# A change to a kernel

A Trainium2 kernel in raw Bass. Each change is traced through the code before it is run; then its result is given, and at the end why.

## The inputs

The reference program's inputs, by name, type and shape:

~~~text
L0_attn_x: float32 [2, 1024, 128]
L0_attn_q_w: float32 [128, 128]
L0_attn_q_b: float32 [128]
L0_attn_k_w: float32 [128, 128]
L0_attn_k_b: float32 [128]
L0_attn_v_w: float32 [128, 128]
L0_attn_v_b: float32 [128]
L0_attn_out_w: float32 [128, 128]
L0_attn_out_b: float32 [128]
L0_attn_proj: float32 [32, 8]
L0_attn_gamma: float32 [128]
L0_attn_beta: float32 [128]
L0_ffn_norm_w: float32 [128]
L0_ffn_wq: float32 [128, 2048]
L0_ffn_keys: float32 [8, 32, 2, 128]
L0_ffn_expert_down: float32 [1024, 128]
L0_ffn_expert_up: float32 [1024, 128]
L1_attn_Wq: float32 [128, 128]
L1_attn_Wk: float32 [128, 128]
L1_attn_Wv: float32 [128, 128]
L1_attn_Wo: float32 [128, 128]
L1_ffn_gate_w: float32 [15, 128]
L1_ffn_fc1_w: float32 [15, 256, 128]
L1_ffn_fc1_b: float32 [15, 256]
L1_ffn_geglu_mult: float32 [15, 128]
L1_ffn_fc2_w: float32 [15, 128, 128]
L1_ffn_fc2_b: float32 [15, 128]
L1_ffn_s_fc1_w: float32 [512, 128]
L1_ffn_s_fc1_b: float32 [512]
L1_ffn_s_geglu_mult: float32 [256]
L1_ffn_s_fc2_w: float32 [128, 256]
L1_ffn_s_fc2_b: float32 [128]
L2_attn_Wq: float32 [2, 128, 128]
L2_attn_Wk: float32 [128, 128]
L2_attn_Wv: float32 [128, 128]
L2_attn_Wo: float32 [128, 256]
L2_ffn_router_weight: float32 [32, 128]
L2_ffn_e_score_bias: float32 [32]
L2_ffn_gate_up_proj: float32 [32, 128, 128]
L2_ffn_down_proj: float32 [32, 128, 64]
L2_ffn_shared_gate_w: float32 [128, 128]
L2_ffn_shared_up_w: float32 [128, 128]
L2_ffn_shared_down_w: float32 [128, 128]
L3_attn_Wq: float32 [128, 1024]
L3_attn_Wk: float32 [128, 1024]
L3_attn_Wv: float32 [128, 1024]
L3_attn_Wg: float32 [128, 1024]
L3_attn_Wa: float32 [128, 16]
L3_attn_ba: float32 [16]
L3_attn_Wo: float32 [1024, 128]
L3_attn_gn_w: float32 [1024]
L3_attn_gn_b: float32 [1024]
L3_ffn_w_gate: float32 [352, 128]
L3_ffn_w_up: float32 [352, 128]
L3_ffn_w_down: float32 [128, 352]
~~~

## The kernel

This version passes the check below. Parts that the changes do not touch are left out, as marked.

~~~python
from contextlib import ExitStack
from itertools import zip_longest
import numpy as np
import concourse.bass as bass
from concourse import mybir
FP32 = mybir.dt.float32
FP32R = mybir.dt.float32r
BF16 = mybir.dt.bfloat16
I32 = mybir.dt.int32
ALU = mybir.AluOpType
ACT = mybir.ActivationFunctionType
AX = mybir.AxisListType
P = 128
B = 2
T = 1024
NT = B * T // P
CT = T // P
GT = 4
NG = NT // GT
LN_EPS = 1e-5
BIG = 1e30
# ... lines 22 to 28 stand in the diff
    unit_gated unit_product unit_weighted unit_rounded unit_hidden unit_down unit_down_out unit_turned unit_added
""", """
    fv_tile fv_qk fv_biased fv_squared fv_v fv_v_out fv_maps fv_features fv_scores fv_masked fv_sums
    fv_sums_out fv_k_tok fv_k_tok_out fv_state fv_state_new fv_sums_tok fv_attn fv_attn_t fv_attn_t_out
    fv_out fv_res fv_var fv_std fv_biased_x
""", """
    po_tile po_qkv po_qkv_out po_attn po_attn_t po_attn_t_out po_out po_added
""", """
    ro_x_in ro_proj ro_turned ro_v ro_v_out ro_scores ro_max ro_exp ro_probs_t ro_probs_t_low ro_probs_t_high
    ro_sum ro_norm ro_out_t ro_out_t_copied ro_out ro_added
""", """
    f4_x_rounded f4_x_t f4_x_copied f4_tiles f4_products f4_gated f4_h f4_h_up f4_h_rounded f4_h_t f4_h_t_out
    f4_out f4_added
""", """
    dg_x_high dg_logits dg_abs dg_soft dg_alpha dg_cum dg_diff
    dh_weights dh_decays dh_proj dh_half dh_qk dh_spread dh_v dh_v_out dh_decayed_v dh_query_cum
    dh_query_exp dh_scaled dh_k_tok dh_k_tok_out dh_scores dh_exponents dh_exp dh_weighted dh_state dh_states
    dh_o dh_o_out
    do_moments do_means do_var do_std do_wg do_gates_ps do_gates do_gated do_out do_added
""")
# ... lines 49 to 59 left out
        self.sem = sem
        self.base = 1
    def at(self, n):
        return self.base + n
    def passed(self, n):
        self.base += n
class Core:
    def __init__(self, nc, ctx):
        self.nc, self.ctx = nc, ctx
# ... lines 69 to 84 left out
        self.ones = self.keep("ones", [P, P])
        self.ones_row = self.ones[0:1, :]
# ... lines 87 to 90 left out
    def scratch(self, ctx, name, shape, dt=FP32):
        self.names += 1
        return ctx.enter_context(self.nc.sbuf_tensor(f"{name}_{self.names}", shape, dt))
    def counter(self, name):
        return self.counters[name]
def constants(k, x_dram, load=None):
    nc = k.nc
    x_in = k.counter("x_in")
    x_in.base = 0
    with nc.Block() as block:
# ... lines 101 to 117 left out
        def _(pool):
            nc.gpsimd.memset(k.ones[:], 1.0)
            nc.gpsimd.drain()
            nc.gpsimd.affine_select(k.ident[:], k.ones[:], pattern=[[1, P]], base=0, channel_multiplier=-1,
                                    compare_op=ALU.is_equal, fill=0.0)
            nc.gpsimd.affine_select(k.causal[:], k.ones[:], pattern=[[1, P]], base=0, channel_multiplier=-1,
                                    compare_op=ALU.is_ge, fill=0.0)
# ... lines 125 to 133 left out
def norm(k, rms_eps=None, load=None, turn=True):
    nc = k.nc
    var_ready, std_ready, affine = k.counter("norm_var_ready"), k.counter("norm_std_ready"), k.counter("norm_affine")
    xn_ready_act = k.counter("xn_ready_act")
    xn_ready, transposed, copied = k.counter("xn_ready"), k.counter("xn_transposed"), k.counter("xnT_copied")
    roots = 1 if rms_eps is None else 2
    ACT_TILE = GT - 1
    with ExitStack() as ctx:
# ... lines 142 to 190 left out
        def _(act):
# ... lines 192 to 197 left out
                                     scale=rstd[:, t:t + 1]).then_inc(xn_ready_act.sem, 1)
            for g in range(NG if turn else 0):
                act.wait_ge(transposed.sem, transposed.at(g + 1))
                nc.scalar.copy(k.xnT[:, g * 512:(g + 1) * 512], k.bank[g][:]).then_inc(copied.sem, 1)
    var_ready.passed(roots)
    std_ready.passed(roots)
    affine.passed(1)
    xn_ready.passed(NT - NG)
    xn_ready_act.passed(NG)
    transposed.passed(NG * turn)
    copied.passed(NG * turn)
PK_H, PK_K, PK_TOP = 8, 32, 16
PK_E = PK_K * PK_K
RMS_EPS = 1e-5
NEG = -3.0e38
PK_BEST = 8
PK_RECTS = []
_at = 2 * PK_K
for _i0, _i1, _j0, _j1 in ((1, 2, 1, 8), (2, 4, 1, 5), (4, 8, 1, 3)):
    PK_RECTS.append((_i0, _i1, _j0, _j1, _at))
# ... lines 218 to 224 stand in the diff
        self.simw = k.scratch(ctx, "pk_simw", [P, 2 * PK_H * PK_K])
        self.down = k.scratch(ctx, "pk_down", [P, PK_E])
        self.up = k.scratch(ctx, "pk_up", [P, PK_E // P, P])
        self.pick = k.scratch(ctx, "pk_pick", [P, PK_K, PK_K], FP32R)
        loaded, folded, scaled = k.counter("loaded"), k.counter("pk_folded"), k.counter("pk_scaled")
        with ExitStack() as inner:
            wq = k.scratch(inner, "pk_wq", [P, 2 * PK_H, P])
            keys = k.scratch(inner, "pk_keys", [P, 2 * PK_H, PK_K])
            nw = k.scratch(inner, "pk_norm_w", [P, 1])
            def load(sp):
                sp.dma_start(wq[:], wqT.rearrange("(h c) d -> c h d", c=P)).then_inc(loaded.sem, 16)
                sp.dma_start(keys[:], keysT).then_inc(loaded.sem, 16)
                sp.dma_start(nw[:], norm_w).then_inc(loaded.sem, 16)
                sp.dma_start(self.down[:], downT).then_inc(loaded.sem, 16)
                sp.dma_start(self.up[:], up.rearrange("(c p) d -> p c d", p=P)).then_inc(loaded.sem, 16)
            constants(k, x_dram, load)
            block = inner.enter_context(nc.Block())
            @block.gpsimd
            def _(pool):
# ... lines 244 to 247 left out
            @block.tensor
            def _(pe):
                pe.wait_ge(loaded.sem, loaded.at(80))
                for h in range(2 * PK_H):
                    ins = nc.tensor.matmul(k.bank[0][:, h * PK_K:(h + 1) * PK_K], wq[:, h, :], keys[:, h, :],
                                           start=True, stop=True)
                ins.then_inc(folded.sem, 1)
            @block.vector
            def _(dve):
                dve.wait_ge(loaded.sem, loaded.at(80))
                nc.vector.tensor_scalar(self.down[:], self.down[:], nw[:, 0:1], None, ALU.mult)
                dve.wait_ge(folded.sem, folded.at(1))
                nc.vector.tensor_scalar(self.simw[:], k.bank[0][:], nw[:, 0:1], None,
                                        ALU.mult).then_inc(scaled.sem, 1)
        loaded.passed(80)
        folded.passed(1)
        scaled.passed(1)
def product_key_ffn(k, pk, load=None):
    nc = k.nc
# ... lines 267 to 275 stand in the diff
    with ExitStack() as ctx:
        xt = k.scratch(ctx, "pk_xt", [P, 2, P])
        sims2 = k.scratch(ctx, "pk_sims", [P, 2, PK_H, 2, PK_K])
        parts = k.scratch(ctx, "pk_sim_parts", [P, PK_H, 2, 2 * PK_K], FP32R)
        both = k.scratch(ctx, "pk_sim_both", [P, 2, PK_H, P], FP32R)
        best = k.scratch(ctx, "pk_best", [P, PK_H, 2, PK_BEST])
        not_best = k.scratch(ctx, "pk_not_best", [P, PK_H, PK_K])
        cand = k.scratch(ctx, "pk_cand", [P, PK_H, PK_CAND])
# ... lines 284 to 290 stand in the diff
        weights = k.scratch(ctx, "pk_weights", [P, PK_E])
        halved = k.scratch(ctx, "pk_halved", [P, NT, P])
        block = ctx.enter_context(nc.Block())
# ... lines 294 to 299 stand in the diff
                if since(i, 2):
                    pool.wait_ge(hidden.sem, hidden.at(2 * i - 2))
                nc.gpsimd.tensor_copy(xt[:, odd, :], k.xnT[:, bass.ts(i, P)]).then_inc(tile_in.sem, 1)
            def split_low(i, odd):
                pool.wait_ge(sim_high.sem, sim_high.at(i + 1))
                nc.gpsimd.tensor_tensor(parts[:, :, 1, :], sims2[:, odd].rearrange("p h a k -> p h (a k)"),
                                        parts[:, :, 0, :].bitcast(FP32), ALU.subtract).then_inc(sim_low.sem, 1)
            def add_candidates(i, odd):
                sims = sims2[:, odd]
                pool.wait_ge(best_ready.sem, best_ready.at(i + 1))
                nc.gpsimd.tensor_tensor(cand[:, :, 0:PK_K], sims[:, :, 0, :],
                                        best[:, :, 1, 0:1].to_broadcast([P, PK_H, PK_K]), ALU.add)
                nc.gpsimd.tensor_tensor(cand[:, :, PK_K:2 * PK_K], sims[:, :, 1, :],
                                        best[:, :, 0, 0:1].to_broadcast([P, PK_H, PK_K]), ALU.add)
                for i0, i1, j0, j1, at in PK_RECTS:
                    m, n = i1 - i0, j1 - j0
                    nc.gpsimd.tensor_tensor(
                        cand[:, :, at:at + m * n].rearrange("p h (i j) -> p h i j", i=m),
                        best[:, :, 0, i0:i1].unsqueeze(3).to_broadcast([P, PK_H, m, n]),
                        best[:, :, 1, j0:j1].unsqueeze(2).to_broadcast([P, PK_H, m, n]), ALU.add)
                nc.gpsimd.drain()
                pool.wait_ge(second.sem, second.at(i + 1))
# ... lines 322 to 330 stand in the diff
                pool.wait_ge(product.sem, product.at(i))
                nc.gpsimd.tensor_tensor(weights[:], added_sb[:], gelus[:, odd, :], ALU.mult).then_inc(weighted.sem, 1)
            def period(i, odd, first=False, last=False, ahead=True):
                if not last:
                    add_candidates(i + 1, 1 - odd)
                pair(i, 0)
                if not first:
                    weight(i - 1, 1 - odd)
# ... lines 339 to 345 stand in the diff
            take(1, 1)
            split_low(0, 0)
            add_candidates(0, 0)
            split_low(1, 1)
            period(0, 0, first=True)
            with pool.Fori(0, NT // 2 - 2) as j:
                for i, odd in ((2 * j + 1, 1), (2 * j + 2, 0)):
                    period(i, odd)
            period(NT - 3, 1)
            period(NT - 2, 0, ahead=False)
            period(NT - 1, 1, last=True, ahead=False)
            weight(NT - 1, 1)
        @block.tensor
        def _(pe):
            def project(i, odd):
                pe.wait_ge(tile_in.sem, tile_in.at(i + 1))
                if since(i, 2):
                    pe.wait_ge(gelu.sem, gelu.at(2 * i - 2))
                nc.tensor.matmul(high_ps, xt[:, odd, :], pk.simw[:], start=True, stop=True).then_inc(sim.sem, 1)
            def turn(i, e):
# ... lines 366 to 368 left out
                elif since(i, 2):
                    pe.wait_ge(product_out.sem, product_out.at(i - 2))
                for j in range(HEADS):
                    ins = nc.tensor.transpose(to[:, j * P:(j + 1) * P],
                                              parts[:, HEADS * e + j, :, :].rearrange("p s k -> p (s k)").bitcast(FP32),
                                              k.ident[:])
                ins.then_inc(sim_t.sem, 1)
            def hide(i, odd, e):
                to = (low_ps, high_ps)[e]
                if e == 0 and since(i, 2):
                    pe.wait_ge(product_out.sem, product_out.at(i - 1))
                pe.wait_ge(sim_t_out.sem, sim_t_out.at(2 * NT if isinstance(i, int) and i == NT - 1 else 2 * i + 4))
                for c in range(NCH // 2):
                    at = e * HALF + c * P
                    ins = nc.tensor.matmul(to[:, c * P:(c + 1) * P], pk.down[:, at:at + P], xt[:, odd, :], start=True,
                                           stop=True)
                ins.then_inc(hidden.sem, 1)
            def sum_halves(i, odd, h):
                n = PK_H * i + h
# ... lines 388 to 395 stand in the diff
                                           start=True, stop=True)
                ins.then_inc(sums.sem, 1)
            def combine(h, first=False, last=False):
                for j in range(NCH):
                    ins = nc.tensor.matmul(comb_ps[j // 4][:, (j % 4) * P:(j % 4 + 1) * P],
                                           chosen[:, h, j * P:(j + 1) * P], k.ident[:],
                                           start=(first and j % 4 == 0), stop=last, is_transpose=True,
# ... lines 403 to 414 stand in the diff
                    pe.wait_ge(weighted.sem, weighted.at(i + 1))
                    pe.wait_ge(gelu.sem, gelu.at(2 * NT if isinstance(i, int) and i == NT - 1 else 2 * i + 3))
                for c in chunks:
                    ins = nc.tensor.matmul(low_ps[:, 0:P], weights[:, c * P:(c + 1) * P], pk.up[:, c, :],
                                           start=(c == 0), stop=(c == NCH - 1))
                if NCH - 1 in chunks:
                    ins.then_inc(product.sem, 1)
            def period(i, odd, first=False, last=False, ahead=True):
                for h in range(PK_H):
                    if h + 2 < PK_H:
                        sum_halves(i, odd, h + 2)
                    elif not last:
# ... lines 427 to 433 stand in the diff
                        if not first:
                            combine_head(i - 1, PK_H - 1)
                        if not last:
                            turn(i + 1, 1)
                    if h == 2:
                        hide(i, odd, 0)
                    if h == 3:
                        hide(i, odd, 1)
                    if h == 4:
                        combine_pair(i, 0)
                    if h == 5:
                        if not first:
                            multiply(i - 1, (0, 1))
# ... lines 447 to 453 stand in the diff
                        combine_pair(i, 1)
                        if not first:
                            multiply(i - 1, (5, 6, 7))
            project(0, 0)
            turn(0, 0)
            turn(0, 1)
            pe.wait_ge(sim_t_out.sem, sim_t_out.at(1))
            project(1, 1)
            sum_halves(0, 0, 0)
            sum_halves(0, 0, 1)
            period(0, 0, first=True)
            with pe.Fori(0, NT // 2 - 2) as j:
                for i, odd in ((2 * j + 1, 1), (2 * j + 2, 0)):
                    period(i, odd)
# ... lines 468 to 474 stand in the diff
        def _(act):
            def read_sims(i, odd):
                act.wait_ge(sim.sem, sim.at(i + 1))
                nc.scalar.copy(sims2[:, odd].rearrange("p h a k -> p (h a k)"), high_ps).then_inc(sim_out.sem, 1)
                nc.scalar.copy(parts[:, :, 0, :], high_ps.rearrange("p (h n) -> p h n", h=PK_H)).then_inc(sim_high.sem, 1)
            def read_turned(i, odd, e):
                act.wait_ge(sim_t.sem, sim_t.at(2 * i + e + 1))
                nc.scalar.copy(both[:, odd, HEADS * e:HEADS * (e + 1), :].rearrange("p h n -> p (h n)"),
                               (high_ps, low_ps)[e]).then_inc(sim_t_out.sem, 1)
            def read_hidden(i, odd, e):
                act.wait_ge(hidden.sem, hidden.at(2 * i + e + 1))
                nc.scalar.activation(gelus[:, odd, half_of(e)], (low_ps, high_ps)[e], ACT.Gelu).then_inc(gelu.sem, 1)
# ... lines 487 to 496 stand in the diff
            def read_product(i):
                act.wait_ge(product.sem, product.at(i + 1))
                nc.scalar.mul(halved[:, i, :], low_ps[:, 0:P], 0.5).then_inc(product_out.sem, 1)
            def period(i, odd, first=False, second_tile=False, last=False, ahead=True):
                for h in range(PK_H):
                    if h + 2 < PK_H:
                        read_sums(i, h + 2)
                    elif not last:
                        read_sums(i + 1, h + 2 - PK_H)
                    if h == 0 and not first and not second_tile:
                        read_product(i - 2)
                    if h == 0 and not last:
                        read_turned(i + 1, 1 - odd, 0)
                    if h == 1:
                        if not last:
                            read_turned(i + 1, 1 - odd, 1)
                        if not first:
                            read_added(i - 1)
                    if h == 3:
# ... lines 516 to 519 left out
                        read_sims(i + 2, odd)
            read_sims(0, 0)
            read_turned(0, 0, 0)
            read_turned(0, 0, 1)
            read_sims(1, 1)
            read_sums(0, 0)
            read_sums(0, 1)
            period(0, 0, first=True)
            period(1, 1, second_tile=True)
            with act.Fori(0, NT // 2 - 2) as j:
                for i, odd in ((2 * j + 2, 0), (2 * j + 3, 1)):
                    period(i, odd)
            period(NT - 2, 0, ahead=False)
            period(NT - 1, 1, last=True, ahead=False)
            read_product(NT - 2)
            read_added(NT - 1)
            read_product(NT - 1)
        @block.vector
        def _(dve):
            LOWER, UPPER = range(HEADS), range(HEADS, PK_H)
# ... lines 540 to 546 stand in the diff
                if PK_H - 1 in heads:
                    ins.then_inc(best_ready.sem, 1)
            def find_not_best(i, odd):
                nc.vector.drain()
                nc.vector.tensor_tensor(not_best[:], sims2[:, odd, :, 1, :],
                                        best[:, :, 1, 0:1].to_broadcast([P, PK_H, PK_K]),
                                        ALU.not_equal).then_inc(second.sem, 1)
            def find_top(i, heads):
                if 0 in heads:
                    dve.wait_ge(cand_ready.sem, cand_ready.at(i + 1))
                    nc.vector.memset(top[:, 0, 8:16], 0.0)
                for h in heads:
                    nc.vector.max(top[:, h, 0:8], cand[:, h, :])
                nc.vector.drain()
            def leave_top_out(heads):
                for h in heads:
                    nc.vector.match_replace(cand_rest[:, h, :], top[:, h, 0:8], cand[:, h, :], NEG)
            def find_rest(odd):
                nc.vector.drain()
# ... lines 566 to 578 stand in the diff
                                               sums_sb[:, b, :].rearrange("p (e n) -> p e n", e=2),
# ... lines 580 to 586 stand in the diff
                        find_best(i + 1, 1 - odd, LOWER)
                    if h == 1:
                        find_best(i + 1, 1 - odd, UPPER)
                        find_not_best(i + 1, 1 - odd)
                    if h == 3:
                        find_top(i + 1, LOWER)
                    if h == 4:
                        find_top(i + 1, UPPER)
                    if h == 5:
                        leave_top_out(LOWER)
                    if h == 6:
                        leave_top_out(UPPER)
                    if h == 7:
                        find_rest(1 - odd)
            find_best(0, 0, LOWER)
            find_best(0, 0, UPPER)
            find_not_best(0, 0)
            find_top(0, range(PK_H))
            leave_top_out(LOWER)
            leave_top_out(UPPER)
            find_rest(0)
            period(0, 0)
            with dve.Fori(0, NT // 2 - 1) as j:
                for i, odd in ((2 * j + 1, 1), (2 * j + 2, 0)):
                    period(i, odd)
            period(NT - 1, 1, last=True)
            dve.wait_ge(product_out.sem, product_out.at(NT))
            nc.vector.tensor_tensor(k.x[:], k.x[:], halved[:], ALU.add)
# ... lines 615 to 624 stand in the diff
class Experts:
    def __init__(self, tag, experts, top, halves, shared_units, func, biased):
        self.tag, self.experts, self.top, self.halves = tag, experts, top, halves
        self.units = experts // halves + shared_units
        self.columns = self.units * halves
        self.func, self.biased = func, biased
        self.width = 3 * P + (3 if biased else 0)
        assert self.columns <= PART
GEGLU = Experts("geglu", experts=15, top=3, halves=1, shared_units=2, func=ACT.Gelu, biased=True)
SWIGLU = Experts("swiglu", experts=32, top=6, halves=2, shared_units=1, func=ACT.Silu, biased=False)
GEGLU_SUM_EPS = 1e-20
SWIGLU_SUM_MIN = 1e-12
UNITS_IN = ("units_in_0", "units_in_1", "units_in_2", "units_in_3")
LOADS = len(UNITS_IN)
class ExpertInputs:
    def __init__(self, k, ctx, m, raw, units_dram, gate_dram, key_bias_dram=None, down_bias_dram=None):
        s = lambda name, shape: k.scratch(ctx, m.tag + "_" + name, shape)
        self.m, self.raw = m, raw
        self.gate = s("gate", [P, m.experts])
        self.key_bias = s("key_bias", [P, m.experts]) if key_bias_dram is not None else None
        self.down_bias = s("down_bias", [P, P]) if m.biased else None
        self.dram = units_dram, gate_dram, key_bias_dram, down_bias_dram
        self.loaded = k.counter("loaded_" + m.tag)
        self.units_in = [k.counter(n) for n in UNITS_IN]
# ... lines 649 to 677 left out
def experts_ffn(k, ew, load_next=None):
# ... lines 679 to 689 left out
    (var_ready, std_ready, affine, xn_ready_act, xn_ready, transposed, copied, logits, shifted, exped, comb_ready, comb_t,
     comb_high, comb_low, cleared, w_high, w_low_pool, w_low_dve, w_set, x_rounded, x_low_ready, gate_done, up_done,
     comb_done, gated, product, weighted, rounded, hidden, down, down_out, turned, added) = [k.counter(n) for n in names]
# ... lines 693 to 701 left out
    with ExitStack() as ctx:
# ... lines 703 to 710 left out
        top = s("top", [P, NT, 8])
        st, r = s("stat", [P, NT]), s("recip", [P, NT])
        tok = s("comb_tok", [P, NT, 2, PART])
        unused = s("unused", [P, 2])
# ... lines 715 to 726 left out
        def _(pool):
# ... lines 728 to 731 left out
            def split_hidden(i):
                pool.wait_ge(rounded.sem, rounded.at(i + 1))
                nc.gpsimd.tensor_tensor(hid_low[:, i % HB, :], hid[:, i % HB, :], hid_high[:, i % HB, :].bitcast(FP32),
                                        ALU.subtract).then_inc(hidden.sem, 1)
# ... lines 736 to 745 left out
        def _(pe):
# ... lines 747 to 792 left out
            def project_up(i):
                if i == 1:
                    pe.wait_ge(shifted.sem, shifted.at(1))
                if i >= 2:
                    pe.wait_ge(product.sem, product.at(i - 1))
                project(up_ps[i % 2], 0, i).then_inc(up_done.sem, 1)
            def spread_comb(i):
# ... lines 800 to 804 left out
                if i >= 2:
                    pe.wait_ge(weighted.sem, weighted.at(i - 1))
                nc.tensor.matmul(comb_ps[i % 2], pick[:, u, :], comb[:, group_of(g)], start=True,
                                 stop=True).then_inc(comb_done.sem, 1)
            def project_down(i):
# ... lines 810 to 823 left out
                pe.wait_ge(hidden.sem, hidden.at(i + 1))
# ... lines 825 to 854 left out
        def _(act):
# ... lines 856 to 858 left out
            def read_x(g):
                act.wait_ge(transposed.sem, transposed.at(g + 1))
                nc.scalar.copy(k.xnT[:, group_of(g)], norm_ps[g]).then_inc(copied.sem, 1)
                nc.scalar.copy(x_high[:, group_of(g)], norm_ps[g]).then_inc(x_rounded.sem, 1)
            def round_weights(first, end):
                for u in range(first, end if new else first):
                    act.wait_ge(inp.part_of(u).sem, inp.part_of(u).at(16))
                    nc.scalar.copy(high[:, u, :], raw[:, u, 0:3 * P]).then_inc(w_high.sem, 1)
            def round_comb(g):
                act.wait_ge(comb_t.sem, comb_t.at(g + 1))
                nc.scalar.copy(comb[:, group_of(g)], comb_t_ps).then_inc(comb_high.sem, 1)
            def activate(i):
                act.wait_ge(gate_done.sem, gate_done.at(i + 1))
                if i >= 2:
                    act.wait_ge(product.sem, product.at(i - 1))
                b = small[:, i % U, 1:2] if m.biased else 0.0
                nc.scalar.activation(gact[:, i % 2, :], gate_ps[i % 2], m.func, bias=b).then_inc(gated.sem, 1)
            def round_hidden(i):
                act.wait_ge(weighted.sem, weighted.at(i + 1))
                if i >= HB:
                    act.wait_ge(down.sem, down.at(i - HB + 1))
                nc.scalar.copy(hid_high[:, i % HB, :], hid[:, i % HB, :]).then_inc(rounded.sem, 1)
            def read_out(g):
# ... lines 882 to 884 left out
                nc.scalar.copy(out_t[:], out_ps[g % 2]).then_inc(down_out.sem, 1)
# ... lines 886 to 897 left out
            nc.scalar.activation(unused[:, 0:1], k.ones[:, 0:1], ACT.Exp)
# ... lines 899 to 901 left out
            nc.scalar.activation(unused[:, 1:2], k.ones[:, 0:1], m.func)
            if m.biased and new:
                act.wait_ge(inp.units_in[LOADS - 1].sem, inp.units_in[LOADS - 1].at(16))
                nc.scalar.copy(small[:], raw[:, :, 3 * P:3 * P + 3])
# ... lines 906 to 922 left out
        def _(dve):
# ... lines 924 to 932 left out
            def rank(tiles):
                for t in tiles:
                    nc.vector.max(top[:, t, :], ranked[:, t, :])
                nc.vector.drain()
            def choose(tiles):
                ts, n = slice(tiles[0], tiles[-1] + 1), len(tiles)
                nc.vector.tensor_tensor(key[:, ts, :], ranked[:, ts, :], over(top[:, ts, m.top - 1], n), ALU.is_ge)
# ... lines 940 to 969 left out
            def multiply(i):
# ... lines 971 to 977 left out
                ins.then_inc(product.sem, 1)
            def hide(i):
                nc.vector.drain()
                dve.wait_ge(comb_done.sem, comb_done.at(i + 1))
                if i >= HB:
                    dve.wait_ge(hidden.sem, hidden.at(i - HB + 1))
# ... lines 984 to 988 left out
                ins.then_inc(weighted.sem, 1)
# ... lines 990 to 1082 left out
    for sig in (gate_done, up_done, comb_done, gated, product, weighted, rounded, hidden, down):
# ... lines 1084 to 1092 left out
def favor_attention(k, a):
# ... lines 1094 to 1098 left out
    (loaded, set_up, tile_in, qk_ps, biased, squared, v_ps, v_out, maps, features, scores, masked, sums, sums_out, k_tok,
     k_tok_out, state_ps, state_new, sums_tok, attn, attn_t, attn_t_out, out, res, var_ready,
     std_ready, biased_x) = [k.counter(n) for n in names]
    H, D, G, V, NGR, SETS = FV_H, FV_D, FV_G, FV_V, FV_GR, FV_SETS
    after = lambda c, b: (c, 1) if b == 0 else (c + 1, 0)
    before = lambda c, b: (c, 0) if b else (c - 1, 1)
    with ExitStack() as ctx:
# ... lines 1106 to 1111 left out
        pair = lambda name, shape: [s(f"{name}{b}", shape) for b in range(B)]
        xt, qk, kf = pair("xt", [P, P]), pair("qk", [P, SETS, 2, P]), pair("kf", [P, NGR, P])
        qx = pair("qx", [P, NGR, G, P])
        val, prod, ktok = pair("val", [P, H, V]), pair("prod", [P, NGR, G, P]), pair("ktok", [P, NGR * P])
        state = pair("state", [P, NGR, G, V])
        sums_sb = pair("sums", [P, NGR * P])
# ... lines 1118 to 1155 left out
        def _(pe):
# ... lines 1157 to 1183 left out
            def score(c, b, i):
                pe.wait_ge(masked.sem, masked.at(2 * (B * c + b) + i))
# ... lines 1186 to 1190 left out
            def add_past(c, b):
                pe.wait_ge(sums_out.sem, sums_out.at(B * c + b))
# ... lines 1193 to 1196 left out
            def add_tile(c, b, i):
                n = B * c + b
                pe.wait_ge(masked.sem, masked.at(2 * n + i + 1))
# ... lines 1200 to 1203 left out
                if i:
                    ins.then_inc(sums.sem, 1)
# ... lines 1206 to 1214 left out
            def turn_sums(c, b):
                n = B * c + b
                pe.wait_ge(sums_out.sem, sums_out.at(n + 1))
                pe.wait_ge(res.sem, res.at(n))
                for g in range(NGR):
                    ins = nc.tensor.transpose(tok_ps[:, g * P:(g + 1) * P], sums_sb[b][:, g * P:(g + 1) * P], k.ident[:])
# ... lines 1221 to 1260 left out
        def _(act):
# ... lines 1262 to 1276 left out
            def read_keys(c, b):
                act.wait_ge(k_tok.sem, k_tok.at(B * c + b + 1))
                nc.scalar.copy(ktok[b][:], key_ps[:]).then_inc(k_tok_out.sem, 1)
            def read_sums(c, b):
                act.wait_ge(sums.sem, sums.at(B * c + b + 1))
                nc.scalar.copy(sums_sb[b][:], sum_ps[:]).then_inc(sums_out.sem, 1)
            def read_attention(c, b):
                act.wait_ge(attn_t.sem, attn_t.at(B * c + b + 1))
                nc.scalar.copy(at_T[:], tok_ps[:, 0:P]).then_inc(attn_t_out.sem, 1)
# ... lines 1286 to 1308 left out
        def _(dve):
# ... lines 1310 to 1318 left out
            def mask(c, b, i):
                dve.wait_ge(scores.sem, scores.at(2 * (B * c + b) + i + 1))
                for j in range(2):
                    ins = nc.vector.tensor_tensor(prod[b][:, 2 * i + j, :, :],
                                                  score_ps[j][:].rearrange("p (h n) -> p h n", h=G),
                                                  k.causal[:].unsqueeze(1).to_broadcast([P, G, P]), ALU.mult)
                ins.then_inc(masked.sem, 1)
# ... lines 1326 to 1343 left out
            def unit(c, b, first=False, second=False, last=False):
                if not last:
                    read_qk(*after(c, b))
                mask(c, b, 0)
# ... lines 1348 to 1353 left out
                mask(c, b, 1)
# ... lines 1355 to 1395 left out
    for sig in (tile_in, qk_ps, biased, squared, v_ps, v_out, sums, sums_out, k_tok, k_tok_out, state_ps, state_new,
                sums_tok, attn, attn_t, attn_t_out, out, res):
        sig.passed(NT)
    for sig in (maps, features, scores, masked):
# ... lines 1400 to 1402 left out
def position_attention(k, a):
    nc = k.nc
    names = ("loaded", "po_tile", "po_qkv", "po_qkv_out", "po_attn", "po_attn_t", "po_attn_t_out", "po_out", "po_added")
    loaded, tile_in, qkv, qkv_out, attn, attn_t, attn_t_out, out, added = [k.counter(n) for n in names]
    H, D = PO_H, PO_D
    with ExitStack() as ctx:
# ... lines 1409 to 1462 left out
        def _(act):
            def read(c, odd):
# ... lines 1465 to 1467 left out
                for b in range(B):
                    nc.scalar.activation(qk[:, odd, b, :], qkv_ps[odd][b][:, 0:2 * P], ACT.Relu)
                    ins = nc.scalar.copy(v[:, odd, b, :], qkv_ps[odd][b][:, 2 * P:3 * P])
                ins.then_inc(qkv_out.sem, 1)
            def read_turned(c):
                act.wait_ge(attn_t.sem, attn_t.at(c + 1))
                nc.scalar.copy(at_T[:].rearrange("p b d -> p (b d)"), turn_ps[:, 0:B * P]).then_inc(attn_t_out.sem, 1)
# ... lines 1475 to 1532 left out
def rope_attention(k, a):
# ... lines 1534 to 1537 left out
    (loaded, set_up, x_in, proj, turned, v_ps, v_out, scores, maxed, exped, probs_t, low_out, high_out, summed, normed,
     out_t, out_t_out, out, added) = [k.counter(n) for n in names]
    H, R = RO_H, RO_H + 1
    SCALE = float(P) ** -0.5
    with ExitStack() as ctx:
# ... lines 1543 to 1552 left out
        sums, rec = s("sums", [P, 4, 2]), s("rec", [P, 4])
# ... lines 1554 to 1564 left out
        def _(pool):
# ... lines 1566 to 1568 left out
            nc.gpsimd.affine_select(mask16[:], zeros[:], pattern=[[-1, P]], base=0, channel_multiplier=1,
                                    compare_op=ALU.is_ge, fill=-BIG).then_inc(set_up.sem, 1)
# ... lines 1571 to 1657 left out
        def _(act):
            with act.Fori(0, B) as b:
                act.wait_ge(v_ps.sem, v_ps.at(b + 1))
                act.wait_ge(summed.sem, summed.at(U * b))
                for i in range(2):
                    ins = nc.scalar.copy(v[:, 4 * i:4 * i + 4, :].rearrange("p c d -> p (c d)"), bank[6 + i][:])
                ins.then_inc(v_out.sem, 1)
                def exponentiate(u):
# ... lines 1666 to 1669 left out
                    for i, width in halves(qt):
                        ins = nc.scalar.activation(probs[:, u % 2, i * 512:i * 512 + width], bank[2 * (u % 2) + i][:, 0:width],
                                                   ACT.Exp, bias=nmx[:, u % 2:u % 2 + 1], scale=SCALE,
                                                   accum_out=sums[:, u % 4, i:i + 1])
                    ins.then_inc(exped.sem, 1)
                def read_high(u):
# ... lines 1676 to 1679 left out
                    nc.scalar.copy(probsT[:, u % 2, 4:4 + width // P, :].rearrange("p c d -> p (c d)"),
                                   bank[5][:, 0:width]).then_inc(high_out.sem, 1)
                for u in range(U + 4):
                    if u >= 3 and (u - 3) % H == H - 1:
                        act.wait_ge(out_t.sem, out_t.at(CT * b + (u - 3) // H + 1))
                        nc.scalar.copy(o_T[:], bank[7][:, 0:H * P]).then_inc(out_t_out.sem, 1)
# ... lines 1686 to 1690 left out
        def _(dve):
            dve.wait_ge(loaded.sem, loaded.at(80))
            with dve.Fori(0, B) as b:
# ... lines 1694 to 1721 left out
                def read_low(u):
# ... lines 1723 to 1729 left out
                    if qt >= 4:
                        nc.vector.tensor_tensor(sums[:, u % 4, 0:1], sums[:, u % 4, 0:1], sums[:, u % 4, 1:2], ALU.add)
                        nc.vector.drain()
                    nc.vector.reciprocal(rec[:, u % 4:u % 4 + 1], sums[:, u % 4, 0:1])
# ... lines 1734 to 1804 left out
class Fp4Weights:
    def __init__(self, k, ctx, a):
# ... lines 1807 to 1811 left out
        self.k, self.dram, self.loaded = k, a, k.counter("f4_loaded")
# ... lines 1813 to 1817 left out
    def quantise(self):
        k, rows, cols, loaded = self.k, self.rows, self.cols, self.loaded
        nc = k.nc
        rounded, turned = k.counter("f4_rounded"), k.counter("f4_turned")
        with ExitStack() as inner:
# ... lines 1823 to 1843 left out
            def _(act):
                act.wait_ge(turned.sem, turned.at(1))
                for i in range(2):
                    nc.scalar.copy(self.up[:, i, :], k.bank[i][:, 0:F4_I])
                for c, (at, n) in enumerate(F4_CHUNKS):
                    nc.scalar.copy(self.down[0:n, c, :], k.bank[2][0:n, c * P:(c + 1) * P])
# ... lines 1850 to 1852 left out
def fp4_ffn(k, f4):
# ... lines 1854 to 1857 left out
    (x_rounded, x_t, x_copied, tiles, products, gated, hidden, h_up, h_rounded, h_t, h_t_out, out, added) = [
        k.counter(n) for n in names]
# ... lines 1860 to 1862 left out
    with ExitStack() as ctx:
# ... lines 1864 to 1899 left out
        def _(pe):
# ... lines 1901 to 1905 left out
            def project(i):
                pe.wait_ge(tiles.sem, tiles.at(i + 1))
                pe.wait_ge(hidden.sem, hidden.at(i))
# ... lines 1909 to 1935 left out
        def _(act):
            for g in range(NG):
                act.wait_ge(x_t.sem, x_t.at(g + 1))
                nc.scalar.copy(k.xnT[:, g * 512:(g + 1) * 512], bank[g][:]).then_inc(x_copied.sem, 1)
            def gate(i):
                act.wait_ge(products.sem, products.at(i + 1))
                act.wait_ge(hidden.sem, hidden.at(i))
# ... lines 1943 to 1945 left out
            def transposed(i):
                act.wait_ge(h_t.sem, h_t.at(i + 1))
                for j in range(S):
                    nc.scalar.copy(hT[:, j, 0:2, :].rearrange("p c d -> p (c d)"), bank[4 + j][:, 0:2 * P])
                    n = F4_CHUNKS[2][1]
                    ins = nc.scalar.copy(hT[0:n, j, 2, :], bank[4 + j][0:n, 2 * P:3 * P])
# ... lines 1952 to 1960 left out
        def _(dve):
# ... lines 1962 to 1976 left out
            def step(i, odd):
# ... lines 1978 to 1980 left out
                ins.then_inc(hidden.sem, 1)
# ... lines 1982 to 1997 left out
    for sig in (tiles, products, gated, hidden, h_up, h_rounded, h_t, h_t_out, out, added):
# ... lines 1999 to 2019 left out
def decay_gates(k, a, alpha, decay, x_parts, ident16, mask16):
# ... lines 2021 to 2023 left out
    loaded, x_high, logits, absolute, soft, alpha_ready, cum, diff = [k.counter(n) for n in names]
    with ExitStack() as ctx:
# ... lines 2026 to 2038 left out
        def _(pool):
# ... lines 2040 to 2042 left out
            nc.gpsimd.affine_select(mask16[:].rearrange("p (g n) -> p g n", g=GT),
                                    zeros[:].rearrange("p (g n) -> p g n", g=GT), pattern=[[0, GT], [1, P]], base=0,
                                    channel_multiplier=-1, compare_op=ALU.is_ge, fill=-BIG)
# ... lines 2046 to 2048 left out
        def _(pe):
# ... lines 2050 to 2056 left out
            nc.tensor.matmul(bank[2][:, 0:NT * H], k.ones[:], la[:], start=True, stop=True).then_inc(cum.sem, 1)
# ... lines 2058 to 2093 left out
def decay_heads(k, a, alpha, decay, x_parts, oT, stats, ident16, mask16):
# ... lines 2095 to 2100 left out
    (loaded, weights, decays, proj, half, qk_ready, spread, v_ps, v_out, v_decayed, query_cum, query_exp, scaled, k_tok,
     k_tok_out, scores, exponents, exped, weighted, state_ps, states, o_ps_ready, o_out) = [k.counter(n) for n in names]
    GROUPS = (0, 2, 1, 3)
    LAST = NG - 1
    after = lambda p, q: (p, q + 1) if q < LAST else (p + 1, 0)
    before = lambda p, q: (p, q - 1) if q else (p - 1, LAST)
    with ExitStack() as ctx:
# ... lines 2108 to 2181 left out
        def _(pe):
# ... lines 2183 to 2230 left out
            def score(p, q):
                n = NG * p + q
                pe.wait_ge(spread.sem, spread.at(n + 1))
                pe.wait_ge(weighted.sem, weighted.at(2 * n))
# ... lines 2235 to 2239 left out
            def attend(p, q):
# ... lines 2241 to 2247 left out
                pe.wait_ge(weighted.sem, weighted.at(2 * n + 2))
# ... lines 2249 to 2277 left out
        def _(act):
# ... lines 2279 to 2286 left out
            def decay_queries(p, q):
                for side in range(2):
                    act.wait_ge(query_cum.sem, query_cum.at(2 * (NG * p + q) + side + 1))
                    sums = exp_ps[side][:].rearrange("p (t h n) -> p t h n", t=2, h=2)
                    for h in range(2):
                        rows = slice(h * D, (h + 1) * D)
                        ins = nc.scalar.activation(qe[rows, q % 2, side * 2 * P:(side + 1) * 2 * P]
                                                   .rearrange("p (t n) -> p t n", t=2), sums[rows, :, h, :], ACT.Exp)
                    ins.then_inc(query_exp.sem, 1)
            def read_keys(p, q):
                act.wait_ge(k_tok.sem, k_tok.at(NG * p + q + 1))
                nc.scalar.copy(ktok[:], state_bank[:]).then_inc(k_tok_out.sem, 1)
            def decay_scores(p, q):
                n = NG * p + q
                for i in range(2):
                    act.wait_ge(exponents.sem, exponents.at(2 * n + i + 1))
                    act.wait_ge(weighted.sem, weighted.at(2 * n))
# ... lines 2304 to 2309 left out
            def read_attention(p, q):
                g = GROUPS[q]
                act.wait_ge(o_ps_ready.sem, o_ps_ready.at(NG * p + q + 1))
                nc.scalar.copy(oT[:, p, g * 512:(g + 1) * 512], o_ps[:]).then_inc(o_out.sem, 1)
# ... lines 2314 to 2334 left out
        def _(dve):
# ... lines 2336 to 2344 left out
            def weigh(p, q):
                n = NG * p + q
                dve.wait_ge(scores.sem, scores.at(n + 1))
                for i in range(2):
                    dve.wait_ge(exped.sem, exped.at(2 * n + i + 1))
                    nc.vector.tensor_tensor(pr[:, q % 2, i, :], score_ps[i][:], ex[:, i, :], ALU.mult).then_inc(weighted.sem, 1)
# ... lines 2351 to 2384 left out
            nc.vector.tensor_copy(ones_r[:], k.ones[:])
# ... lines 2386 to 2399 left out
    for sig in (proj, half, qk_ready, query_cum, query_exp, exponents, exped, weighted):
        sig.passed(NP * NG * 2)
def decay_output(k, a, x_parts, oT, stats):
# ... lines 2403 to 2407 left out
    (loaded, moments, means, var_ready, std_ready, wg_parts, gates_ps, gates, gated, out, added) = [k.counter(n) for n in names]
    G = NP * B
    with ExitStack() as ctx:
# ... lines 2411 to 2458 left out
        def _(act):
            act.wait_ge(loaded.sem, loaded.at(80))
            nc.scalar.copy(wg_high[:], wg[:]).then_inc(wg_parts.sem, 1)
# ... lines 2462 to 2554 left out
def store(k, out):
    nc = k.nc
    stored = k.counter("stored")
# ... lines 2558 to 2575 left out
    mult = np.concatenate([f["L1_ffn_geglu_mult"], f["L1_ffn_s_geglu_mult"].reshape(2, P)])
# ... lines 2577 to 2635 left out
~~~

## The check

Each version is built for the chip and then run in the instruction-level simulator with its race detector on. The run must end, and the outputs must be finite and agree with the reference within bounds. A version can fail by a data race, a semaphore race, a deadlock, NaN or inf, wrong values, a read of memory that it has not written, or a refusal by the build. The simulator fills memory that was never written with NaN and refuses most reads of bytes that still belong to an earlier tile. The race detector takes semaphore waits and drains, with what follows from them, as order. Queue order serves between TensorE's matmuls and transposes, except in the row-tile case below; on another engine it does not order a compute instruction's write after an earlier compute instruction's read, whatever the distance. It also counts as data races, when nothing orders them, two engines on one PSUM bank and 32-partition quadrant, reads included; two matmuls from different row tiles of one tiling mode into one bank and quadrant; and two Pool instructions in which different Q7 cores both read or both write the same 16 partitions, the cores being counted from each operand's start partition. A wait on an engine's compute instruction covers its earlier compute instructions. Most reads of SBUF or PSUM bytes last written under another tensor's name are refused, padding included.

## Change 1, to the kernel above

~~~diff
--- before.py
+++ after.py
@@ -22,7 +22,7 @@
 STAGE_COUNTERS = ("""
     pk_tile_in pk_sim pk_sim_out pk_sim_t pk_sim_t_out pk_sim_high pk_sim_low pk_best pk_second pk_cand
     pk_sums pk_sums_out pk_masked pk_paired pk_combined pk_added_out pk_hidden pk_gelu pk_weighted
-    pk_product pk_product_out pk_folded pk_scaled
+    pk_product pk_product_out pk_folded pk_scaled pk_masked_pool pk_least
 """, """
     route_logits route_shifted route_exp route_comb route_comb_t route_comb_high route_comb_low route_cleared
     units_high units_low_pool units_low_dve units_set unit_x_high unit_x_low unit_gate unit_up unit_comb
@@ -218,7 +218,10 @@
     _at += (_i1 - _i0) * (_j1 - _j0)
 PK_CAND = _at
 PK_UNDER = 1.0 - 2.0 ** -21
-PK_PAIRS = PK_H // 2
+PK_PAIRS = 2
+PK_POOL_HEAD = 4
+PK_MASKED = PK_H - 1
+PK_COMBINED = PK_H - PK_PAIRS
 class ProductKeys:
     def __init__(self, k, ctx, x_dram, wqT, keysT, downT, up, norm_w):
         nc = k.nc
@@ -267,9 +270,9 @@
     norm(k, RMS_EPS, load)
     names = ("pk_tile_in", "pk_sim", "pk_sim_out", "pk_sim_high", "pk_sim_low", "pk_sim_t", "pk_sim_t_out", "pk_best",
              "pk_second", "pk_cand", "pk_sums", "pk_sums_out", "pk_masked", "pk_paired", "pk_combined", "pk_added_out",
-             "pk_hidden", "pk_gelu", "pk_weighted", "pk_product", "pk_product_out")
+             "pk_hidden", "pk_gelu", "pk_weighted", "pk_product", "pk_product_out", "pk_masked_pool", "pk_least")
     (tile_in, sim, sim_out, sim_high, sim_low, sim_t, sim_t_out, best_ready, second, cand_ready, sums, sums_out, masked,
-     paired, combined, added_out, hidden, gelu, weighted, product, product_out) = [k.counter(n) for n in names]
+     paired, combined, added_out, hidden, gelu, weighted, product, product_out, masked_pool, least_ready) = [k.counter(n) for n in names]
     NCH = PK_E // P
     HALF = PK_E // 2
     HEADS = PK_H // 2
@@ -284,7 +287,7 @@
         cand_rest = k.scratch(ctx, "pk_cand_rest", [P, PK_H, PK_CAND])
         top = k.scratch(ctx, "pk_top", [P, PK_H, PK_TOP])
         least2 = k.scratch(ctx, "pk_least", [P, 2, PK_H])
-        sums_sb = k.scratch(ctx, "pk_sums", [P, 2, PK_E])
+        sums_sb = k.scratch(ctx, "pk_sums", [P, 3, PK_E])
         chosen = k.scratch(ctx, "pk_chosen", [P, PK_H, PK_E])
         gelus = k.scratch(ctx, "pk_gelus", [P, 2, PK_E])
         added_sb = k.scratch(ctx, "pk_added", [P, PK_E])
@@ -294,6 +297,8 @@
         sums_ps, comb_ps, low_ps, high_ps = k.banks[:, 0:4, :], k.bank[4:6], k.bank[6], k.bank[7]
         half_of = lambda e: slice(e * HALF, (e + 1) * HALF)
         since = lambda i, n: not isinstance(i, int) or i >= n
+        buffer_of = lambda h: 2 if h == PK_POOL_HEAD else h % 2
+        masked_to = lambda i, h: PK_MASKED * i + (h + 1 if h < PK_POOL_HEAD else h)
         @block.gpsimd
         def _(pool):
             def take(i, odd):
@@ -322,9 +327,17 @@
                 nc.gpsimd.tensor_tensor(cand[:, :, PK_K:2 * PK_K], cand[:, :, PK_K:2 * PK_K], not_best[:],
                                         ALU.mult).then_inc(cand_ready.sem, 1)
             def pair(i, c):
-                pool.wait_ge(masked.sem, masked.at(PK_H * i + 2 * c + 2))
+                pool.wait_ge(masked.sem, masked.at(masked_to(i, 2 * c + 1)))
                 nc.gpsimd.tensor_tensor(chosen[:, 2 * c, :], chosen[:, 2 * c, :], chosen[:, 2 * c + 1, :],
                                         ALU.add).then_inc(paired.sem, 1)
+            def mask_head(i, odd):
+                if since(i, 1):
+                    pool.wait_ge(combined.sem, combined.at(PK_COMBINED * (i - 1) + 5))
+                pool.wait_ge(least_ready.sem, least_ready.at(i + 1))
+                pool.wait_ge(sums_out.sem, sums_out.at(PK_H * i + PK_POOL_HEAD + 1))
+                nc.gpsimd.scalar_tensor_tensor(chosen[:, PK_POOL_HEAD, :], sums_sb[:, 2, :],
+                                               least2[:, odd, PK_POOL_HEAD:PK_POOL_HEAD + 1], sums_sb[:, 2, :],
+                                               op0=ALU.is_ge, op1=ALU.mult).then_inc(masked_pool.sem, 1)
             def weight(i, odd):
                 pool.wait_ge(added_out.sem, added_out.at(i + 1))
                 pool.wait_ge(gelu.sem, gelu.at(2 * i + 2))
@@ -339,7 +352,7 @@
                 if ahead:
                     take(i + 2, odd)
                 pair(i, 1)
-                pair(i, 2)
+                mask_head(i, odd)
                 if ahead:
                     split_low(i + 2, odd)
             take(0, 0)
@@ -388,8 +401,12 @@
                 b = h % 2
                 if h == 0:
                     pe.wait_ge(sim_t_out.sem, sim_t_out.at(2 * i + 2))
-                if since(i, 1) or h >= 2:
-                    pe.wait_ge(masked.sem, masked.at(n - 1))
+                if h == PK_POOL_HEAD + 2:
+                    pe.wait_ge(sums_out.sem, sums_out.at(n - 1))
+                elif h >= 2:
+                    pe.wait_ge(masked.sem, masked.at(masked_to(i, h - 2)))
+                elif since(i, 1):
+                    pe.wait_ge(masked.sem, masked.at(masked_to(i - 1, PK_H + h - 2)))
                 for e in range(2):
                     ins = nc.tensor.matmul(sums_ps[:, 2 * b + e, :], both[:, odd, h, :],
                                            pk.pick[:, e * PK_K // 2:(e + 1) * PK_K // 2, :].rearrange("p i j -> p (i j)"),
@@ -403,12 +420,15 @@
                                            skip_group_check=True)
                 ins.then_inc(combined.sem, 1)
             def combine_pair(i, c):
-                pe.wait_ge(paired.sem, paired.at((PK_PAIRS - 1) * i + c + 1))
+                pe.wait_ge(paired.sem, paired.at(PK_PAIRS * i + c + 1))
                 if c == 0:
                     pe.wait_ge(added_out.sem, added_out.at(i))
                 combine(2 * c, first=(c == 0))
             def combine_head(i, h):
-                pe.wait_ge(masked.sem, masked.at(PK_H * i + h + 1))
+                if h == PK_POOL_HEAD:
+                    pe.wait_ge(masked_pool.sem, masked_pool.at(i + 1))
+                else:
+                    pe.wait_ge(masked.sem, masked.at(masked_to(i, h)))
                 combine(h, last=(h == PK_H - 1))
             def multiply(i, chunks):
                 if 0 in chunks:
@@ -427,7 +447,8 @@
                         sum_halves(i + 1, 1 - odd, h + 2 - PK_H)
                     if h == 0:
                         if not first:
-                            combine_pair(i - 1, 2)
+                            combine_head(i - 1, PK_H - 2)
+                            combine_head(i - 1, PK_POOL_HEAD)
                         if not last:
                             turn(i + 1, 0)
                     if h == 1:
@@ -447,7 +468,7 @@
                         if ahead:
                             project(i + 2, odd)
                     if h == 6:
-                        combine_head(i, PK_H - 2)
+                        combine_head(i, PK_POOL_HEAD + 1)
                         if not first:
                             multiply(i - 1, (2, 3, 4))
                     if h == 7:
@@ -468,7 +489,8 @@
             period(NT - 3, 1)
             period(NT - 2, 0, ahead=False)
             period(NT - 1, 1, last=True, ahead=False)
-            combine_pair(NT - 1, 2)
+            combine_head(NT - 1, PK_H - 2)
+            combine_head(NT - 1, PK_POOL_HEAD)
             combine_head(NT - 1, PK_H - 1)
             multiply(NT - 1, range(NCH))
         @block.scalar
@@ -487,10 +509,12 @@
             def read_sums(i, h):
                 b = h % 2
                 act.wait_ge(sums.sem, sums.at(PK_H * i + h + 1))
-                nc.scalar.copy(sums_sb[:, b, :].rearrange("p (e n) -> p e n", e=2),
+                if h == PK_POOL_HEAD and since(i, 1):
+                    act.wait_ge(masked_pool.sem, masked_pool.at(i))
+                nc.scalar.copy(sums_sb[:, buffer_of(h), :].rearrange("p (e n) -> p e n", e=2),
                                sums_ps[:, 2 * b:2 * b + 2, :]).then_inc(sums_out.sem, 1)
             def read_added(i):
-                act.wait_ge(combined.sem, combined.at((PK_PAIRS + 1) * (i + 1)))
+                act.wait_ge(combined.sem, combined.at(PK_COMBINED * (i + 1)))
                 act.wait_ge(weighted.sem, weighted.at(i))
                 nc.scalar.copy(added_sb[:].rearrange("p (e n) -> p e n", e=2),
                                k.banks[:, 4:6, :]).then_inc(added_out.sem, 1)
@@ -540,7 +564,7 @@
             def find_best(i, odd, heads):
                 if 0 in heads:
                     dve.wait_ge(sim_out.sem, sim_out.at(i + 1))
-                    nc.vector.memset(least2[:, odd, :], 0.0)
+                    nc.vector.memset(top[:, 0, 0:8], 0.0)
                 for h in heads:
                     for a in range(2):
                         ins = nc.vector.max(best[:, h, a, :], sims2[:, odd, h, a, :])
@@ -566,13 +590,14 @@
                 for h in range(PK_H):
                     nc.vector.max(top[:, h, 8:16], cand_rest[:, h, :])
                 nc.vector.drain()
-                nc.vector.tensor_scalar(least2[:, odd, :], top[:, :, PK_TOP - 1], 0.0, PK_UNDER, ALU.max, ALU.mult)
+                nc.vector.tensor_scalar(least2[:, odd, :], top[:, :, PK_TOP - 1], 0.0, PK_UNDER, ALU.max,
+                                        ALU.mult).then_inc(least_ready.sem, 1)
                 nc.vector.drain()
             def mask(i, odd, h):
                 n = PK_H * i + h
                 b = h % 2
-                if since(i, 1) and h in (0, 2, 4, 7):
-                    dve.wait_ge(combined.sem, combined.at((PK_PAIRS + 1) * (i - 1) + {0: 1, 2: 3, 4: 4, 7: 5}[h]))
+                if since(i, 1) and h in (0, 2, 6, 7):
+                    dve.wait_ge(combined.sem, combined.at(PK_COMBINED * (i - 1) + {0: 1, 2: 3, 6: 4, 7: 6}[h]))
                 dve.wait_ge(sums_out.sem, sums_out.at(n + 1))
                 nc.vector.scalar_tensor_tensor(chosen[:, h, :].rearrange("p (e n) -> p e n", e=2),
                                                sums_ps[:, 2 * b:2 * b + 2, :], least2[:, odd, h:h + 1],
@@ -580,7 +605,8 @@
                                                op0=ALU.is_ge, op1=ALU.mult).then_inc(masked.sem, 1)
             def period(i, odd, last=False):
                 for h in range(PK_H):
-                    mask(i, odd, h)
+                    if h != PK_POOL_HEAD:
+                        mask(i, odd, h)
                     if last:
                         continue
                     if h == 0:
@@ -615,10 +641,13 @@
     for s in (tile_in, sim, sim_out, sim_high, sim_low, best_ready, second, cand_ready, added_out, weighted, product,
               product_out):
         s.passed(NT)
-    for s in (sums, sums_out, masked):
+    for s in (sums, sums_out):
         s.passed(NT * PK_H)
-    paired.passed(NT * (PK_PAIRS - 1))
-    combined.passed(NT * (PK_PAIRS + 1))
+    masked.passed(NT * PK_MASKED)
+    for s in (masked_pool, least_ready):
+        s.passed(NT)
+    paired.passed(NT * PK_PAIRS)
+    combined.passed(NT * PK_COMBINED)
     for s in (sim_t, sim_t_out, hidden, gelu):
         s.passed(2 * NT)
 PART = P // 2
~~~

### Trace

1. The diff, hunk by hunk.
 - Counters `pk_masked_pool` and `pk_least` are added to the first stage.
 - `PK_PAIRS` goes from 4 to 2; `PK_POOL_HEAD = 4`, `PK_MASKED = 7` and `PK_COMBINED = 6` are new.
 - `sums_sb` grows from 2 to 3 buffers.
 - `buffer_of` and `masked_to` are new.
 - Pool: `pair` waits on a new count, `mask_head` is added, `pair(i, 2)` is removed.
 - PE: `sum_halves` waits change. Combining becomes pair 0, head 5, pair 1, then heads 6, 4, 7 in the next period.
 - ACT: `read_sums` sends head 4 to buffer 2; `read_added` waits for 6 per tile.
 - DVE: the memset moves from `least2` to `top[:, 0, 0:8]`, `least_ready` is incremented, head 4 is skipped, `combined` counts change.
 - The `passed` totals change.

2. Mask counts. DVE masks heads 0,1,2,3,5,6,7, so `masked` gains 7 per tile. `masked_to(i, h)` gives 7i+1..7i+4 for heads 0..3 and 7i+5, 7i+6, 7i+7 for heads 5, 6, 7. `pair(i, 0)` waits 7i+2 (head 1) and `pair(i, 1)` waits 7i+4 (head 3). Both are exact. For i=15 the last value is 112, which matches `NT * PK_MASKED` with NT=16.

3. Combine counts. Period i of PE issues pair 0 at h=4, head 5 at h=6 and pair 1 at h=7. Heads 6 and 4 follow at h=0 of period i+1 and head 7 at h=1. These are increments 6i+1 to 6i+6. The tail after period 15 issues 6, 4, 7, giving 96. `read_added(i)` waits 6(i+1). The matmul with `first` is still pair 0 and the one with `last` is still head 7, so the start flags of banks 4 and 5 still come first and no second group opens before the old one ends. `combine_pair(i, 0)` still waits `added_out.at(i)`.

4. Is `chosen` overwritten early? For tile i, DVE waits on increments of tile i-1.
 - Head 0 waits 1: pair 0 was read, and that PE instruction waited `paired`, so the Pool read of chosen[1] is covered too.
 - Head 2 waits 3: pair 1, which covers heads 2 and 3 and also head 5 (increment 2).
 - Head 6 waits 4 and head 7 waits 6, matching their own combines.
 - Head 4 is written by Pool after `combined.at(PK_COMBINED * (i - 1) + 5)`, which is its own combine.
 All eight rows close.

5. PSUM sums banks. Even heads use banks 0-1, odd heads 2-3. Head 6 overwrites head 4, whose only reader is now ACT. PE waits `sums_out.at(n - 1)` with n=8i+6, so 8i+5, the exact increment of `read_sums(i, 4)`. Head 4 waits for head 2's mask (7i+3), and head 7 for head 5's (7i+5). Head 0 of the next tile waits 7(i-1)+6 and head 1 waits 7(i-1)+7. DVE reads a bank only after `sums_out.at(n + 1)`, so ACT and DVE do not meet on one bank. No collision follows.

6. `sums_sb` buffers. Could ACT's head 6 copy into buffer 0 overtake the mask of head 2, now its previous user? The copy waits `sums` of head 6. PE issued that after head 4's matmul, before which it waited for `masked` of head 2. The order is transitive. Head 0 of the next tile waits through `masked_to(i, 6)`. Buffer 2 is written by ACT after `masked_pool.at(i)`, the end of `mask_head(i-1)`. At i=0 the wait is skipped and nobody has read. Pool reads buffer 2 after `sums_out` 8i+5, so the bytes are written under this name.

7. `least2` now has a Pool reader. The write is `find_rest`, then `least_ready`, 1 for tile 0 and i+2 in DVE period i, total 16. Pool waits `least_ready.at(i + 1)`. Tile i+2 rewrites the same half in DVE period i+1 at h=7. Before it, `mask(i+1, 7)` waits `combined` 6i+6. That includes head 4's combine of tile i, which waited `masked_pool.at(i + 1)`. So the Pool read is finished. The old memset of `least2` at h=0 would have preceded that wait, but it is gone. All eight columns are written by the `tensor_scalar`, so nothing is left uninitialised.

8. The moved memset of `top[:, 0, 0:8]`. Earlier readers are the `match_replace` instructions in `leave_top_out`; `find_rest` opens with a drain after them and closes with another. The next writer is the `max` in `find_top`; `find_not_best` drains in between. Both directions close. The threshold uses column 15, which this memset does not touch.

9. Deadlock, middle trip i=5.
 - PE at h=0 waits `masked_pool.at(5)`, i.e. `mask_head(4)`. That needs `combined` 6·3+5=23, issued by PE at h=0 of period 4; `least_ready` 5, from DVE period 3; `sums_out` 37, from ACT period 4 at h=2.
 - ACT's copy of tile 4 head 4 needs `masked_pool` 4, from Pool period 3.
 - Pool before `mask_head(4)` waits in `weight(3)` on `added_out` 4, from ACT period 4 at h=1, which needs `combined` 24, PE period 4 at h=1. It then waits `masked` 32, head 3.
 - DVE `find_top(6)` in period 5 needs `cand_ready` from Pool period 5, hence `mask_head(4)` and `split_low(6)`; neither needs period 5 of DVE.
 Every edge points backwards.
 First trips: `mask_head(0)` skips `combined`, needs `least_ready` 1 and `sums_out` 5, both free. Last: period 15 of Pool still runs `mask_head(15)`, needing `combined` 89, and PE issues that at h=0 of period 15.

10. Orders lost with `pair(i, 2)`. PE's h=0 wait on it is replaced by one on `mask_head`, at the same place in the Pool queue, so nothing behind it weakens. At h=6 PE now waits only for mask 5 instead of 6. What follows is `sum_halves(i+1, 1)` and `combine_pair(i, 1)`, with their own waits, and `multiply`, whose waits came with chunk 0 at h=5, and `sum_halves(i+1, 0)` already waited 7i+6. `gelus` is still guarded by ACT's `weighted.at(i)` in `read_added`.

11. Legality of the new instruction. All operands of `nc.gpsimd.scalar_tensor_tensor` are SBUF fp32 from partition 0; the scalar is a [P,1] column and no PSUM is touched, which the Trainium skill's GPSIMD reference demands. Each Q7 core keeps its own partitions. The Trainium skill does not say whether this two-operation form builds on Pool, so a small risk stays. In values, comparing and multiplying the fp32 copy gives the same result as reading the bank, since the copy is fp32 to fp32. The summation order changes only by rounding.

12. Space and semaphores. `sums_sb` adds 4096 bytes per partition; the total cannot be formed from the printed lines. The first stage grows from 23 to 25 names, below the 33 of the experts' stage; the code that pairs names with semaphores is left out. `passed` totals are 112, 16, 16, 32 and 96, equal to the increments.

13. Weighing. No race, miscount or cycle was found. The riskiest access is Pool's read of `least2` against DVE's rewrite, closed by `mask(i+1, 7)` waiting `combined` 6i+6. The remaining doubt is the build's acceptance of the Pool instruction. The forecast is a pass.

Verdict before the run: it passes the check (chance of passing: 82 in 100).

### Result

The version was refused by the build.

~~~text
ValueError: I-364: Engine Pool is invalid for TensorScalarPtr instruction. Must be DVE. A scalar_tensor_tensor runs only on the Vector engine (DVE), and the compiler refuses the program. Use nc.vector.scalar_tensor_tensor
  line 302, in product_key_ffn: @block.gpsimd
  line 363, in _: period(0, 0, first=True)
  line 355, in period: mask_head(i, odd)
  line 338, in mask_head: nc.gpsimd.scalar_tensor_tensor(chosen[:, PK_POOL_HEAD, :], sums_sb[:, 2, :],
~~~

## Trying a fix

Step 11 left open whether Pool takes this form; message I-364 answers that `scalar_tensor_tensor` (TensorScalarPtr) must be on DVE. The added `mask_head` issues it at line 338. Pool must mask with its own `tensor_tensor`: compare, drain, multiply, incrementing `masked_pool` last; moving it to DVE would undo the change's purpose entirely.

~~~diff
--- before.py
+++ after.py
@@ -336,7 +336,9 @@
                 pool.wait_ge(least_ready.sem, least_ready.at(i + 1))
                 pool.wait_ge(sums_out.sem, sums_out.at(PK_H * i + PK_POOL_HEAD + 1))
-                nc.gpsimd.scalar_tensor_tensor(chosen[:, PK_POOL_HEAD, :], sums_sb[:, 2, :],
-                                               least2[:, odd, PK_POOL_HEAD:PK_POOL_HEAD + 1], sums_sb[:, 2, :],
-                                               op0=ALU.is_ge, op1=ALU.mult).then_inc(masked_pool.sem, 1)
+                nc.gpsimd.tensor_tensor(chosen[:, PK_POOL_HEAD, :], sums_sb[:, 2, :],
+                                        least2[:, odd, PK_POOL_HEAD:PK_POOL_HEAD + 1].to_broadcast([P, PK_E]), ALU.is_ge)
+                nc.gpsimd.drain()
+                nc.gpsimd.tensor_tensor(chosen[:, PK_POOL_HEAD, :], chosen[:, PK_POOL_HEAD, :], sums_sb[:, 2, :],
+                                        ALU.mult).then_inc(masked_pool.sem, 1)
             def weight(i, odd):
                 pool.wait_ge(added_out.sem, added_out.at(i + 1))
~~~

Pool already runs `tensor_tensor` with broadcast operands and in place. The drain orders the 0/1 mask before the product, and the single increment follows both reads of `sums_sb` and the read of `least2`, so every count stays. No space is added. The remaining risk is whether the build accepts `ALU.is_ge` on Pool, since the printed Pool `tensor_tensor` lines only add, subtract and multiply. A pass is more likely than not. Chance of passing: 73 in 100.

The patched version was refused by the build.

~~~text
AssertionError: tensor_tensor on nc.gpsimd: is_ge with in0 dt.float32, in1 dt.float32 and out dt.float32 has no Pool-engine datapath: with a floating-point out the Pool engine runs only pow, or add, subtract and mult on floating-point inputs (neuron-cc: NCC_IBIR766 "the Pool engine only supports pow/add/subtract/mult for float TensorTensor", or NCC_IXCG966 / NCC_IXCG083 when in0 is a 32- or 64-bit integer); use nc.vector.tensor_tensor
  line 302, in product_key_ffn: @block.gpsimd
  line 365, in _: period(0, 0, first=True)
  line 357, in period: mask_head(i, odd)
  line 338, in mask_head: nc.gpsimd.tensor_tensor(chosen[:, PK_POOL_HEAD, :], sums_sb[:, 2, :],
~~~

### A second try, on top of the first

The first refusal, I-364, is gone; the first patch fell short because the compare it put in `mask_head` is also illegal. With in0, in1 and out all float32, `tensor_tensor` on Pool takes only pow, add, subtract and mult, so `ALU.is_ge` at line 338 is refused. Pool may keep the multiply; the 0/1 mask must come from another engine, as `find_not_best` on DVE already does for `cand`. A repair makes DVE compare `sums_sb` buffer 2 with `least2` into `chosen[:, PK_POOL_HEAD, :]`, after `sums_out` 8i+5 and after `combined` 6(i-1)+5, the last read of that row. `least_ready` moves to this compare, still 16 increments, so `mask_head` waits for the mask itself. DVE still leaves head 4's bank and product alone.

~~~diff
--- before.py
+++ after.py
@@ -336,7 +336,4 @@
                 pool.wait_ge(least_ready.sem, least_ready.at(i + 1))
                 pool.wait_ge(sums_out.sem, sums_out.at(PK_H * i + PK_POOL_HEAD + 1))
-                nc.gpsimd.tensor_tensor(chosen[:, PK_POOL_HEAD, :], sums_sb[:, 2, :],
-                                        least2[:, odd, PK_POOL_HEAD:PK_POOL_HEAD + 1].to_broadcast([P, PK_E]), ALU.is_ge)
-                nc.gpsimd.drain()
                 nc.gpsimd.tensor_tensor(chosen[:, PK_POOL_HEAD, :], chosen[:, PK_POOL_HEAD, :], sums_sb[:, 2, :],
                                         ALU.mult).then_inc(masked_pool.sem, 1)
@@ -593,6 +590,5 @@
                     nc.vector.max(top[:, h, 8:16], cand_rest[:, h, :])
                 nc.vector.drain()
-                nc.vector.tensor_scalar(least2[:, odd, :], top[:, :, PK_TOP - 1], 0.0, PK_UNDER, ALU.max,
-                                        ALU.mult).then_inc(least_ready.sem, 1)
+                nc.vector.tensor_scalar(least2[:, odd, :], top[:, :, PK_TOP - 1], 0.0, PK_UNDER, ALU.max, ALU.mult)
                 nc.vector.drain()
             def mask(i, odd, h):
@@ -610,4 +606,11 @@
                     if h != PK_POOL_HEAD:
                         mask(i, odd, h)
+                    else:
+                        if since(i, 1):
+                            dve.wait_ge(combined.sem, combined.at(PK_COMBINED * (i - 1) + 5))
+                        dve.wait_ge(sums_out.sem, sums_out.at(PK_H * i + PK_POOL_HEAD + 1))
+                        nc.vector.tensor_scalar(chosen[:, PK_POOL_HEAD, :], sums_sb[:, 2, :],
+                                                least2[:, odd, PK_POOL_HEAD:PK_POOL_HEAD + 1], None,
+                                                ALU.is_ge).then_inc(least_ready.sem, 1)
                     if last:
                         continue
~~~

Pool now runs only a float multiply, and DVE uses a `tensor_scalar` form already printed. ACT's rewrite of buffer 2 waits for `masked_pool`, which follows the DVE read through `least_ready`. DVE's rewrite of the row waits for its combine. The new wait on `combined` at head 4 needs only `mask_head(i-1)` and earlier work, so no cycle appears. Totals and space are unchanged. What remains is a fault that the refusals hid in the large change. Chance of passing: 85 in 100.

The patched version passed the check.

The run confirms that DVE's compare and Pool's multiply build together and pass; the patched version was not run on a chip. The refused instructions are gone, so the fault is cured. "must come from another engine" says too much: the second message refuses only a `tensor_tensor` compare. The first try's "Pool must mask with its own `tensor_tensor`" was refuted. DVE takes back head 4's comparison, so it again issues one instruction per tile for that head; Pool keeps the product.

## Why change 1 failed

Two builder rules decide the case, and both come from the messages: the fused compare-and-multiply builds on DVE only, and a float `tensor_tensor` comparison does not build on Pool either. The first refused change 1, the second refused its first repair. Memory, shapes and waits play no part in them. In the passing kernel the fused form was issued in `mask` for all eight heads, on `nc.vector`, which is what protected it.

On a chip. The build refuses this version, so no program exists and nothing reaches a chip.

The trace in hindsight. Step 11 is where the trace went wrong. It checked memory, partitions and the scalar's shape, priced the open question of the engine as a small risk, and step 13 turned that into a forecast of a pass. The printed code gave a warning: the passing kernel's printed `scalar_tensor_tensor` is on `nc.vector`, while the printed Pool arithmetic is `tensor_tensor`. That does not prove a refusal, but someone who knows the builder's engine rule needs only the line in `mask_head`.

Step 12 has a false number. The experts' stage lists 26 names; 33 is the number of counters that `experts_ffn` unpacks, seven of them for the norm. The 25 names of the first stage are still fewer, so its conclusion stands.

Step 10 is right that no needed order is lost. In every period but the last, which has no such call, the wait for 7i+6 that it names in `sum_halves(i+1, 0)` comes in the same h=6 trip, just before `combine_head(i, PK_POOL_HEAD + 1)` waits for 7i+5. The patched version passed with these lines unchanged.

Step 7's Pool read of `least2`, the access that step 13 calls the riskiest, is gone in the patched version: there DVE reads that column.

To carry over. When a change moves an instruction to another engine, check that the engine accepts that instruction and its operation at all, before its memories and waits: `scalar_tensor_tensor` builds on `nc.vector` only, and when it is split, each part needs the same check, since Pool's float `tensor_tensor` takes `ALU.mult` but not `ALU.is_ge`.
